# DLRM tower: gather release, index prefetch, pair loads and the MLP interleaving rescheduled across all five engines

A Trainium2 kernel in raw Bass, reviewed for correctness before it was run.

## The reference

~~~python
import numpy as np
import jax
import jax.numpy as jnp
def _softmax(x, axis=-1):
    return jax.nn.softmax(x, axis=axis)
def _gelu(x):
    return jax.nn.gelu(x, approximate=True)
def _silu(x):
    return jax.nn.silu(x)
def _sigmoid(x):
    return jax.nn.sigmoid(x)
def _layernorm(x, axis=-1, eps=1e-05):
    m = jnp.mean(x, axis=axis, keepdims=True)
    v = jnp.var(x, axis=axis, keepdims=True)
    return (x - m) / jnp.sqrt(v + eps)
def _scatter_add(tgt, idx, src, axis=0):
    return tgt.at[idx].add(src)
def _segment_sum(src, seg, n):
    return jax.ops.segment_sum(src, seg, n)
kernel_name = 'mk_dlrm_tower_d1_rec_r8_6264ca'
def setup_inputs(seed: int=0):
    np.random.seed(seed)
    _w = jnp.asarray
    def _rec_inputs():
        import jax
        import jax.numpy as jnp
        _tk = jax.random.key(seed)
        dense_ctx = jax.random.normal(jax.random.fold_in(_tk, 190), (2048, 16), jnp.float32)
        ids = jnp.stack([jax.random.randint(jax.random.fold_in(_tk, 200 + f), (2048,), 0, v, jnp.int32) for f, v in enumerate([12500, 1250, 1250, 12500, 12500, 1250, 1250, 1000, 1000, 12500, 125000, 1250, 12500, 12500, 12500, 12500, 1000, 1000, 1000, 1000, 1250, 1000, 1000, 1250, 1000, 1250, 1000])], axis=1)
        tbl_0 = 0.05 * jax.random.normal(jax.random.fold_in(_tk, 500 + 0), (12500, 128), jnp.float32)
        tbl_1 = 0.05 * jax.random.normal(jax.random.fold_in(_tk, 500 + 1), (1250, 128), jnp.float32)
        tbl_2 = 0.05 * jax.random.normal(jax.random.fold_in(_tk, 500 + 2), (1250, 128), jnp.float32)
        tbl_3 = 0.05 * jax.random.normal(jax.random.fold_in(_tk, 500 + 3), (12500, 128), jnp.float32)
        tbl_4 = 0.05 * jax.random.normal(jax.random.fold_in(_tk, 500 + 4), (12500, 128), jnp.float32)
        tbl_5 = 0.05 * jax.random.normal(jax.random.fold_in(_tk, 500 + 5), (1250, 128), jnp.float32)
        tbl_6 = 0.05 * jax.random.normal(jax.random.fold_in(_tk, 500 + 6), (1250, 128), jnp.float32)
        tbl_7 = 0.05 * jax.random.normal(jax.random.fold_in(_tk, 500 + 7), (1000, 128), jnp.float32)
        tbl_8 = 0.05 * jax.random.normal(jax.random.fold_in(_tk, 500 + 8), (1000, 128), jnp.float32)
        tbl_9 = 0.05 * jax.random.normal(jax.random.fold_in(_tk, 500 + 9), (12500, 128), jnp.float32)
        tbl_10 = 0.05 * jax.random.normal(jax.random.fold_in(_tk, 500 + 10), (125000, 128), jnp.float32)
        tbl_11 = 0.05 * jax.random.normal(jax.random.fold_in(_tk, 500 + 11), (1250, 128), jnp.float32)
        tbl_12 = 0.05 * jax.random.normal(jax.random.fold_in(_tk, 500 + 12), (12500, 128), jnp.float32)
        tbl_13 = 0.05 * jax.random.normal(jax.random.fold_in(_tk, 500 + 13), (12500, 128), jnp.float32)
        tbl_14 = 0.05 * jax.random.normal(jax.random.fold_in(_tk, 500 + 14), (12500, 128), jnp.float32)
        tbl_15 = 0.05 * jax.random.normal(jax.random.fold_in(_tk, 500 + 15), (12500, 128), jnp.float32)
        tbl_16 = 0.05 * jax.random.normal(jax.random.fold_in(_tk, 500 + 16), (1000, 128), jnp.float32)
        tbl_17 = 0.05 * jax.random.normal(jax.random.fold_in(_tk, 500 + 17), (1000, 128), jnp.float32)
        tbl_18 = 0.05 * jax.random.normal(jax.random.fold_in(_tk, 500 + 18), (1000, 128), jnp.float32)
        tbl_19 = 0.05 * jax.random.normal(jax.random.fold_in(_tk, 500 + 19), (1000, 128), jnp.float32)
        tbl_20 = 0.05 * jax.random.normal(jax.random.fold_in(_tk, 500 + 20), (1250, 128), jnp.float32)
        tbl_21 = 0.05 * jax.random.normal(jax.random.fold_in(_tk, 500 + 21), (1000, 128), jnp.float32)
        tbl_22 = 0.05 * jax.random.normal(jax.random.fold_in(_tk, 500 + 22), (1000, 128), jnp.float32)
        tbl_23 = 0.05 * jax.random.normal(jax.random.fold_in(_tk, 500 + 23), (1250, 128), jnp.float32)
        tbl_24 = 0.05 * jax.random.normal(jax.random.fold_in(_tk, 500 + 24), (1000, 128), jnp.float32)
        tbl_25 = 0.05 * jax.random.normal(jax.random.fold_in(_tk, 500 + 25), (1250, 128), jnp.float32)
        tbl_26 = 0.05 * jax.random.normal(jax.random.fold_in(_tk, 500 + 26), (1000, 128), jnp.float32)
        _rk = jax.random.fold_in(_tk, 7)
        W_top1 = 0.0521996 * jax.random.normal(jax.random.fold_in(_tk, 801), (367, 512), jnp.float32)
        W_top2 = 0.0441942 * jax.random.normal(jax.random.fold_in(_tk, 802), (512, 256), jnp.float32)
        W_top3 = 0.0625 * jax.random.normal(jax.random.fold_in(_tk, 803), (256, 1), jnp.float32)
        b_top1 = jnp.zeros((512,), jnp.float32)
        b_top2 = jnp.zeros((256,), jnp.float32)
        return (dense_ctx, ids, tbl_0, tbl_1, tbl_2, tbl_3, tbl_4, tbl_5, tbl_6, tbl_7, tbl_8, tbl_9, tbl_10, tbl_11, tbl_12, tbl_13, tbl_14, tbl_15, tbl_16, tbl_17, tbl_18, tbl_19, tbl_20, tbl_21, tbl_22, tbl_23, tbl_24, tbl_25, tbl_26, W_top1, b_top1, W_top2, b_top2, W_top3)
    dense_ctx, ids, tbl_0, tbl_1, tbl_2, tbl_3, tbl_4, tbl_5, tbl_6, tbl_7, tbl_8, tbl_9, tbl_10, tbl_11, tbl_12, tbl_13, tbl_14, tbl_15, tbl_16, tbl_17, tbl_18, tbl_19, tbl_20, tbl_21, tbl_22, tbl_23, tbl_24, tbl_25, tbl_26, W_top1, b_top1, W_top2, b_top2, W_top3 = _rec_inputs()
    def _L0_rec_setup():
        import jax, jax.numpy as jnp
        import numpy as np
        B, F, D = (2048, 27, 128)
        _TRIL_I, _TRIL_J = np.tril_indices(F, k=-1)
        key = jax.random.key(seed)
        features = jax.random.normal(key, (B, F, D), dtype=jnp.float32)
        return {'features': features}
    _L0_rec_all = _L0_rec_setup()
    _L0_rec_in = {k: v for k, v in _L0_rec_all.items() if k in ()}
    del _L0_rec_all
    return {'dense_ctx': dense_ctx, 'ids': ids, 'tbl_0': tbl_0, 'tbl_1': tbl_1, 'tbl_2': tbl_2, 'tbl_3': tbl_3, 'tbl_4': tbl_4, 'tbl_5': tbl_5, 'tbl_6': tbl_6, 'tbl_7': tbl_7, 'tbl_8': tbl_8, 'tbl_9': tbl_9, 'tbl_10': tbl_10, 'tbl_11': tbl_11, 'tbl_12': tbl_12, 'tbl_13': tbl_13, 'tbl_14': tbl_14, 'tbl_15': tbl_15, 'tbl_16': tbl_16, 'tbl_17': tbl_17, 'tbl_18': tbl_18, 'tbl_19': tbl_19, 'tbl_20': tbl_20, 'tbl_21': tbl_21, 'tbl_22': tbl_22, 'tbl_23': tbl_23, 'tbl_24': tbl_24, 'tbl_25': tbl_25, 'tbl_26': tbl_26, 'W_top1': W_top1, 'b_top1': b_top1, 'W_top2': W_top2, 'b_top2': b_top2, 'W_top3': W_top3}
def reference(dense_ctx, ids, tbl_0, tbl_1, tbl_2, tbl_3, tbl_4, tbl_5, tbl_6, tbl_7, tbl_8, tbl_9, tbl_10, tbl_11, tbl_12, tbl_13, tbl_14, tbl_15, tbl_16, tbl_17, tbl_18, tbl_19, tbl_20, tbl_21, tbl_22, tbl_23, tbl_24, tbl_25, tbl_26, W_top1, b_top1, W_top2, b_top2, W_top3):
    import jax
    import jax.numpy as jnp
    def _L0_rec_ref(features):
        import jax, jax.numpy as jnp
        import numpy as np
        B, F, D = (2048, 27, 128)
        _TRIL_I, _TRIL_J = np.tril_indices(F, k=-1)
        xactions = jnp.einsum('bfd,bgd->bfg', features, features)
        activations = xactions[:, _TRIL_I, _TRIL_J]
        return activations
    e = jnp.stack([tbl_0[ids[:, 0]], tbl_1[ids[:, 1]], tbl_2[ids[:, 2]], tbl_3[ids[:, 3]], tbl_4[ids[:, 4]], tbl_5[ids[:, 5]], tbl_6[ids[:, 6]], tbl_7[ids[:, 7]], tbl_8[ids[:, 8]], tbl_9[ids[:, 9]], tbl_10[ids[:, 10]], tbl_11[ids[:, 11]], tbl_12[ids[:, 12]], tbl_13[ids[:, 13]], tbl_14[ids[:, 14]], tbl_15[ids[:, 15]], tbl_16[ids[:, 16]], tbl_17[ids[:, 17]], tbl_18[ids[:, 18]], tbl_19[ids[:, 19]], tbl_20[ids[:, 20]], tbl_21[ids[:, 21]], tbl_22[ids[:, 22]], tbl_23[ids[:, 23]], tbl_24[ids[:, 24]], tbl_25[ids[:, 25]], tbl_26[ids[:, 26]]], axis=1)
    z = _L0_rec_ref(e)
    z = z.reshape(z.shape[0], -1)
    h = jnp.concatenate([z, dense_ctx], axis=1)
    h = jnp.maximum(h @ W_top1 + b_top1, 0.0)
    h = jnp.maximum(h @ W_top2 + b_top2, 0.0)
    y = h @ W_top3
    return y
_drawn_inputs = setup_inputs
def setup_inputs(seed=0):
    import zlib
    import numpy as np
    out = dict(_drawn_inputs(seed))
    spreads = {'b_top1': (0.0, 0.1), 'b_top2': (0.0, 0.1)}
    factors = {}
    for name, (base, spread) in spreads.items():
        noise = np.random.default_rng([zlib.crc32(name.encode()), seed]).standard_normal(out[name].shape)
        drawn = base * np.exp(spread * noise) if base else spread * noise
        out[name] = jnp.asarray(drawn.astype(out[name].dtype))
    for name, factor in factors.items():
        out[name] = (out[name] * factor).astype(out[name].dtype)
    return out
~~~

## The kernel before

This version passed the check below.

~~~python
import concourse.bass as bass
from concourse import mybir
from contextlib import ExitStack
VOCAB = [12500, 1250, 1250, 12500, 12500, 1250, 1250, 1000, 1000, 12500, 125000, 1250, 12500, 12500,
         12500, 12500, 1000, 1000, 1000, 1000, 1250, 1000, 1000, 1250, 1000, 1250, 1000]
F = len(VOCAB)
D = 128
SAMPLES = 2048
DENSE = 16
H1, H2 = 512, 256
P = 128
BLOCK = 256
BLOCKS = SAMPLES // BLOCK
HALVES = BLOCK // P
CHUNKS = 8
PICKED = [f for f in range(F) if VOCAB[f] == 1000][:9]
GATHERED = [f for f in range(F) if f not in PICKED]
ROWS = 1000 // CHUNKS
PLACES = GATHERED + PICKED
NG, NP = len(GATHERED), len(PICKED)
ROWS_T = F + NP
GROUP = 3
GROUPS = NG // GROUP
TBANKS = HALVES * GROUPS
PBANKS = (NP + 1) // 2
ONEHOTS = 4
QUADS = 4
SPAN = BLOCK // QUADS
HSPAN = P // QUADS
FILL = 16
GBANKS = BLOCK // (QUADS * FILL)
RING = (F - 1) // 2
WRAPPED = F + RING
ZCHUNKS = 3
AROWS = F // ZCHUNKS
ZROWS = AROWS * RING
DROWS = [0, 5, 11]
DFROM = [0, 0, 5]
N1, N2 = H1 // P, H2 // P
def pair_rows():
    rows = []
    for c in range(ZCHUNKS):
        for k in range(1, RING + 1):
            for a in range(c * AROWS, (c + 1) * AROWS):
                i, j = PLACES[a], PLACES[(a + k) % F]
                i, j = max(i, j), min(i, j)
                rows.append(i * (i - 1) // 2 + j)
    return rows
def row_of(place, p):
    return NP + place if p else F - 1 - place
def dlrm_tower(nc, ids_g, ids_p, tables, dense_t, w1_pairs, w1_dense, b1, w2, b2, w3, out):
    f32, f32r = mybir.dt.float32, mybir.dt.float32r
    i32, f16 = mybir.dt.int32, mybir.dt.float16
    ALU = mybir.AluOpType
    ACT = mybir.ActivationFunctionType
    ctx = ExitStack()
    with ctx:
        def sb(name, shape, dt):
            return ctx.enter_context(nc.sbuf_tensor(name, shape, dt))
        def pb(name):
            return ctx.enter_context(nc.psum_tensor(name, [P, 512], f32))
        def sem(name):
            return ctx.enter_context(nc.semaphore(name))
        idx = sb("idx", [P, 2, HALVES, NG], i32)
        emb = sb("emb", [P, 2, HALVES, NG, D], f32)
        emb_t = sb("emb_t", [P, ROWS_T, BLOCK], f32)
        parts = sb("parts", [ROWS, NP, 2, CHUNKS, D], f32r)
        ids_wide = sb("ids_wide", [ROWS, 2, 2 * BLOCK], i32)
        ids_half = sb("ids_half", [ROWS, 2, 2 * BLOCK], f16)
        row_int = sb("row_int", [P, CHUNKS], i32)
        row_no = sb("row_no", [P, CHUNKS], f32)
        onehot = sb("onehot", [ROWS, ONEHOTS, 2 * BLOCK], f32r)
        ident = sb("ident", [P, P], f32)
        gram = sb("gram", [P, F, SPAN], f32)
        z = sb("z", [P, ZCHUNKS, BLOCK], f32)
        z_parts = sb("z_parts", [P, 2, ZCHUNKS, BLOCK], f32r)
        w1_parts = sb("w1_parts", [P, 2, ZCHUNKS, H1], f32r)
        w2_parts = sb("w2_parts", [P, 2, N1, H2], f32r)
        w3_sb = sb("w3_sb", [P, N2], f32)
        b1_sb = sb("b1_sb", [P, N1], f32)
        b2_sb = sb("b2_sb", [P, N2], f32)
        hid = sb("hid", [P, 2, BLOCK], f32)
        hid1_parts = sb("hid1_parts", [P, 2, N1, BLOCK], f32r)
        y_sb = sb("y_sb", [P, BLOCKS, HALVES], f32)
        stage = emb_t[0:ROWS, NP:F].rearrange("p f s -> p (f s)")
        STAGES = (F - NP) * BLOCK // (CHUNKS * D)
        w1_stage = emb_t[:, F:ROWS_T].rearrange("p f s -> p (f s)")
        w2_stage = gram[:].rearrange("p f s -> p (f s)")
        gram_dram = nc.dram_tensor("gram_dram", (2, QUADS, 32, WRAPPED, SPAN), f32, kind="Internal").ap()
        p_turn = [pb(f"p_turn{i}") for i in range(2)]
        p_pick = [pb(f"p_pick{i}") for i in range(2)]
        p_gram = [pb(f"p_gram{i}") for i in range(2)]
        p_mlp = [pb(f"p_mlp{i}") for i in range(2)]
        table_in = [sem(f"table_in{i}") for i in range(STAGES)]
        weights_in = sem("weights_in")
        idx_in = [sem(f"idx_in{i}") for i in range(2)]
        wide_in = [sem(f"wide_in{i}") for i in range(2)]
        gathers_begun = sem("gathers_begun")
        gathered = [[[sem(f"gathered{p}{h}{g}") for g in range(GROUPS)] for h in range(HALVES)]
                    for p in range(2)]
        z_in = sem("z_in")
        ident_zeroed = sem("ident_zeroed")
        ident_made = sem("ident_made")
        rows_counted = sem("rows_counted")
        rows_known = sem("rows_known")
        gram_zeroed = sem("gram_zeroed")
        table_high = sem("table_high")
        table_split = sem("table_split")
        weight_high = sem("weight_high")
        weight_split = sem("weight_split")
        ids_halved = sem("ids_halved")
        onehot_made = sem("onehot_made")
        onehot_used = sem("onehot_used")
        picked_copied = sem("picked_copied")
        turned = sem("turned")
        turned_copied = sem("turned_copied")
        gram_done = sem("gram_done")
        gram_copied = sem("gram_copied")
        gram_stored = sem("gram_stored")
        z_high = sem("z_high")
        z_split = sem("z_split")
        sum1_done = sem("sum1_done")
        hid1_out = sem("hid1_out")
        hid1_high = sem("hid1_high")
        hid1_split = sem("hid1_split")
        sum2_done = sem("sum2_done")
        hid2_out = sem("hid2_out")
        y_done = sem("y_done")
        y_copied = sem("y_copied")
        y_stored = sem("y_stored")
        WEIGHT_LOADS = ZCHUNKS + 2 + 4
        WEIGHT_PIECES = ZCHUNKS + 1
        Z_LOADS = ZCHUNKS * QUADS + 2
        ZK = [ZROWS + d for d in DROWS]
        def before(b, p, u):
            return b - 1, 1 - p, (u + p - 1)
        def after(b, p, u):
            return b + 1, 1 - p, (u + p)
        def embeddings(p, place, n, sample, samples):
            step = row_of(1, p) - row_of(0, p)
            return bass.AP(emb_t, row_of(place, p) * BLOCK + sample,
                           [[ROWS_T * BLOCK, P], [step * BLOCK, n]] + ([[1, samples]] if samples > 1 else []))
        def is_(b, n):
            return isinstance(b, int) and b == n
        def blocks(eng, step):
            step(0, 0, 0)
            with eng.Fori(0, BLOCKS // 2 - 1) as i:
                step(i * 2 + 1, 1, i)
                step(i * 2 + 2, 0, i + 1)
            step(BLOCKS - 1, 1, BLOCKS // 2 - 1)
        def tables_of(w):
            return range(2 * w, min(2 * w + 2, NP))
        GROUP_PAIRS = [range(g, g + 2) for g in range(0, GROUPS, 2)]
        block = ctx.enter_context(nc.Block())
        @block.sync
        def _(sp):
            def load_idx(b, p):
                sp.dma_start(idx[:, p], ids_g[bass.ds(b, 1)].rearrange("o p h g -> (o p) h g"))\
                    .then_inc(idx_in[p], 16)
            def load_wide(b, p, w):
                n = len(tables_of(w))
                sp.dma_start(ids_wide[:, (p + w) % 2, 0:n * BLOCK],
                             ids_p[bass.ds(b, 1), 2 * w:2 * w + n].rearrange("o n s -> o (n s)")
                             .broadcast_to([ROWS, n * BLOCK])).then_inc(wide_in[(p + w) % 2], 16)
            def load_table(n):
                if n >= STAGES:
                    sp.wait_ge(table_split, n - STAGES + 1)
                sp.dma_start(stage[:, n % STAGES * CHUNKS * D:(n % STAGES + 1) * CHUNKS * D],
                             tables[PICKED[n]].rearrange("(p c) d -> p (c d)", c=CHUNKS))\
                    .then_inc(table_in[n % STAGES], 16)
            load_idx(0, 0)
            load_idx(1, 1)
            for w in range(PBANKS):
                if w >= 2:
                    sp.wait_ge(ids_halved, w - 1)
                load_wide(0, 0, w)
                for n in tables_of(w):
                    load_table(n)
            for c in range(ZCHUNKS):
                sp.dma_start(w1_stage[0:ZROWS, c * H1:(c + 1) * H1], w1_pairs[c * ZROWS:(c + 1) * ZROWS, :])\
                    .then_inc(weights_in, 16)
                if DROWS[c]:
                    sp.dma_start(w1_stage[ZROWS:ZK[c], c * H1:(c + 1) * H1],
                                 w1_dense[DFROM[c]:DFROM[c] + DROWS[c], :]).then_inc(weights_in, 16)
            sp.dma_start(w2_stage[:, 0:N1 * H2].rearrange("p (k n) -> p k n", k=N1),
                         w2.rearrange("(k p) n -> p k n", p=P)).then_inc(weights_in, 16)
            with nc.allow_non_contiguous_dma(reason="small vectors, one value per partition"):
                sp.dma_start(w3_sb[:], w3.rearrange("(k p) o -> p (k o)", p=P)).then_inc(weights_in, 16)
                sp.dma_start(b1_sb[:], b1.rearrange("(k p) -> p k", p=P)).then_inc(weights_in, 16)
                sp.dma_start(b2_sb[:], b2.rearrange("(k p) -> p k", p=P)).then_inc(weights_in, 16)
            for w in range(2):
                sp.wait_ge(ids_halved, PBANKS + w - 1)
                load_wide(1, 1, w)
            def step(b, p, u):
                if not is_(b, BLOCKS - 1):
                    for w in range(2, PBANKS + 2):
                        sp.wait_ge(ids_halved, (b + 1) * PBANKS + (w - 1))
                        if w < PBANKS:
                            load_wide(b + 1, 1 - p, w)
                        else:
                            load_wide(b + 2, p, w - PBANKS)
                    sp.wait_ge(turned, (b + 1) * TBANKS)
                    load_idx(b + 2, p)
                sp.wait_ge(gram_copied, (b + 1) * GBANKS)
                rows = gram_dram[p].rearrange("q a b s -> (q a) b s")
                sp.dma_start(rows[:, 0:F], gram[:]).then_inc(gram_stored, 16)
                sp.dma_start(rows[:, F:WRAPPED], gram[:, 0:RING]).then_inc(gram_stored, 16)
                sp.wait_ge(gram_stored, (b + 1) * 32)
                if is_(b, BLOCKS - 1):
                    sp.wait_ge(z_split, b * ZCHUNKS)
                for c in range(ZCHUNKS):
                    for q in range(QUADS):
                        a = c * AROWS
                        at = a if p else F - 1 - a
                        step = WRAPPED if p else -WRAPPED
                        pairs = bass.AP(gram_dram.tensor,
                                        (((p * QUADS + q) * 32 + at) * WRAPPED + a + 1) * SPAN,
                                        [[SPAN, RING], [(step + 1) * SPAN, AROWS], [1, SPAN]])
                        sp.dma_start(z[0:ZROWS, c, q * SPAN:(q + 1) * SPAN], pairs).then_inc(z_in, 16)
                    if DROWS[c]:
                        sp.dma_start(z[ZROWS:ZK[c], c],
                                     dense_t[DFROM[c]:DFROM[c] + DROWS[c], bass.ds(b, 1), :]
                                     .rearrange("d o s -> d (o s)")).then_inc(z_in, 16)
            blocks(sp, step)
            sp.wait_ge(idx_in[0], 16 * (BLOCKS // 2 + 1))
            for w in range(2):
                sp.wait_ge(wide_in[w], 16 * (BLOCKS * PBANKS // 2 + 1))
            sp.wait_ge(y_copied, BLOCKS + 1)
            sp.dma_start(out, y_sb[:].rearrange("p b h -> p (b h)")).then_inc(y_stored, 16)
            sp.wait_ge(y_stored, 16)
        @block.gpsimd
        def _(pool):
            pool.iota(row_int[:], pattern=[[1, CHUNKS]], base=0, channel_multiplier=CHUNKS)\
                .then_inc(rows_counted, 1)
            pool.memset(ident[:], 0.0).then_inc(ident_zeroed, 1)
            pool.wait_ge(ident_zeroed, 1)
            pool.affine_select(out=ident[:], in_=ident[:], compare_op=ALU.not_equal, fill=1.0, base=0,
                               pattern=[[-1, P]], channel_multiplier=1).then_inc(ident_made, 1)
            def step(b, p, u):
                pool.wait_ge(idx_in[p], (u + 1) * 16)
                pool.sem_inc(gathers_begun, 1)
                for h in range(HALVES):
                    for g in range(NG):
                        pool.indirect_dma_start(
                            emb[:, p, h, g], None, tables[GATHERED[g]],
                            bass.IndirectOffsetOnAxis(idx[:, p, h, g:g + 1], 0),
                        ).then_inc(gathered[p][h][g // GROUP], 16)
            blocks(pool, step)
        @block.tensor
        def _(pe):
            def turn(b, p, u, h, groups):
                for g in groups:
                    r = h * GROUPS + g
                    pe.wait_ge(gathered[p][h][g], (u + 1) * (16 * GROUP))
                    if not (is_(b, 0) and r < 2):
                        pe.wait_ge(turned_copied, b * TBANKS + (r - 1))
                    for k in range(GROUP):
                        last = pe.transpose(p_turn[r % 2][:, k * P:(k + 1) * P],
                                            emb[:, p, h, g * GROUP + k], ident[:])
                    last.then_inc(turned, 1)
            def grams(b, p, h):
                pe.wait_ge(turned_copied, b * TBANKS + (h + 1) * GROUPS)
                if h == 0:
                    pe.wait_ge(picked_copied, (b + 1) * PBANKS)
                for part in range(HSPAN // FILL):
                    v = h * (HSPAN // FILL) + part
                    if not (is_(b, 0) and v < 2):
                        pe.wait_ge(gram_copied, b * GBANKS + (v - 1))
                    for k in range(FILL):
                        for q in range(QUADS):
                            s = h * P + q * HSPAN + part * FILL + k
                            e = emb_t[:, 0 if p == 0 else NP:F if p == 0 else ROWS_T, s]
                            last = pe.matmul(p_gram[v % 2][32 * q:32 * q + F, k * F:(k + 1) * F],
                                             e, e, start=True, stop=True)
                    last.then_inc(gram_done, 1)
            def pick(b, p, u, w):
                if is_(b, 0):
                    pe.wait_ge(table_split, tables_of(w)[-1] + 1)
                if not (is_(b, 0) and w < 2):
                    pe.wait_ge(picked_copied, b * PBANKS + (w - 1))
                for c in range(CHUNKS):
                    pe.wait_ge(onehot_made, b * (CHUNKS * PBANKS) + (CHUNKS * w + c + 1))
                    for n in tables_of(w):
                        cols = slice(n % 2 * BLOCK, (n % 2 + 1) * BLOCK)
                        for part in range(2):
                            last = pe.matmul(p_pick[(p + w) % 2][:, cols], parts[:, n, part, c],
                                             onehot[:, c % ONEHOTS, cols],
                                             start=c == 0 and part == 0 and n % 2 == 0,
                                             stop=c == CHUNKS - 1 and part == 1, skip_group_check=True)
                    last.then_inc(onehot_used, 1)
            def layer1(b, p, u):
                pe.wait_ge(z_split, (b + 1) * ZCHUNKS)
                for n in range(N1):
                    if n == 0:
                        pe.wait_ge(y_copied, b + 1)
                    elif n >= 2:
                        pe.wait_ge(hid1_out, b * N1 + (n - 1))
                    for c in range(ZCHUNKS):
                        for wp, zp in ((0, 0), (0, 1), (1, 0)):
                            last = pe.matmul(p_mlp[n % 2][:, 0:BLOCK],
                                             w1_parts[0:ZK[c], wp, c, n * P:(n + 1) * P],
                                             z_parts[0:ZK[c], zp, c], start=c == 0 and wp == zp == 0,
                                             stop=c == ZCHUNKS - 1 and wp == 1)
                    last.then_inc(sum1_done, 1)
            def layer2(b):
                pe.wait_ge(hid1_split, (b + 1) * N1)
                for m in range(N2):
                    for n in range(N1):
                        for wp, hp in ((0, 0), (0, 1), (1, 0)):
                            last = pe.matmul(p_mlp[m][:, 0:BLOCK], w2_parts[:, wp, n, m * P:(m + 1) * P],
                                             hid1_parts[:, hp, n], start=n == 0 and wp == hp == 0,
                                             stop=n == N1 - 1 and wp == 1)
                    last.then_inc(sum2_done, 1)
            def layer3(b):
                pe.wait_ge(hid2_out, (b + 1) * N2)
                for s in range(HALVES):
                    for m in range(N2):
                        last = pe.matmul(p_mlp[0][:, s:s + 1], hid[:, m, s * P:(s + 1) * P],
                                         w3_sb[:, m:m + 1], start=m == 0, stop=m == N2 - 1)
                last.then_inc(y_done, 1)
            def step(b, p, u):
                nxt, old = after(b, p, u), before(b, p, u)
                if is_(b, BLOCKS - 1):
                    for h in range(HALVES):
                        turn(b, p, u, h, range(GROUPS))
                        grams(b, p, h)
                    layer1(*old)
                    layer2(old[0])
                    layer3(old[0])
                    return
                has_old = not is_(b, 0)
                for k in range(3):
                    turn(b, p, u, 0, GROUP_PAIRS[k])
                    pick(*nxt, k)
                grams(b, p, 0)
                if has_old:
                    layer1(*old)
                turn(b, p, u, 1, GROUP_PAIRS[0])
                if has_old:
                    layer2(old[0])
                pick(*nxt, 3)
                turn(b, p, u, 1, GROUP_PAIRS[1])
                if has_old:
                    layer3(old[0])
                pick(*nxt, 4)
                turn(b, p, u, 1, GROUP_PAIRS[2])
                grams(b, p, 1)
            pe.wait_ge(ident_made, 1)
            pe.wait_ge(gram_zeroed, 1)
            for w in range(PBANKS):
                pick(0, 0, 0, w)
            pe.wait_ge(weight_split, WEIGHT_PIECES)
            blocks(pe, step)
            layer1(BLOCKS - 1, 1, 0)
            layer2(BLOCKS - 1)
            layer3(BLOCKS - 1)
        @block.scalar
        def _(act):
            def halve_ids(b, p, u, w):
                cols = slice(0, len(tables_of(w)) * BLOCK)
                s = (p + w) % 2
                act.wait_ge(wide_in[s], u * (16 * PBANKS) + 16 * ((PBANKS * p + w) // 2 + 1))
                act.activation(ids_half[:, s, cols], ids_wide[:, s, cols], ACT.Copy).then_inc(ids_halved, 1)
            def copy_picked(b, p, w):
                n = tables_of(w)
                act.wait_ge(onehot_used, b * (CHUNKS * PBANKS) + CHUNKS * (w + 1))
                act.activation(embeddings(p, NG + n[0], len(n), 0, BLOCK),
                               p_pick[(p + w) % 2][:, 0:len(n) * BLOCK].rearrange("p (n s) -> p n s", s=BLOCK),
                               ACT.Copy).then_inc(picked_copied, 1)
            def copy_turned(b, p, h, groups):
                for g in groups:
                    r = h * GROUPS + g
                    act.wait_ge(turned, b * TBANKS + (r + 1))
                    act.activation(embeddings(p, g * GROUP, GROUP, h * P, P),
                                   p_turn[r % 2][:, 0:GROUP * P].rearrange("p (k s) -> p k s", k=GROUP),
                                   ACT.Copy).then_inc(turned_copied, 1)
            def copy_gram(b, p, h):
                for part in range(HSPAN // FILL):
                    v = h * (HSPAN // FILL) + part
                    act.wait_ge(gram_done, b * GBANKS + (v + 1))
                    if v == 0 and not is_(b, 0):
                        act.wait_ge(gram_stored, b * 32)
                    columns = bass.AP(gram, (0 if p else F - 1) * SPAN + v * FILL,
                                      [[F * SPAN, P], [SPAN if p else -SPAN, F], [1, FILL]])
                    act.activation(columns, p_gram[v % 2][:, 0:FILL * F].rearrange("p (k f) -> p f k", f=F),
                                   ACT.Copy)\
                        .then_inc(gram_copied, 1)
            def high_of_z(b):
                act.wait_ge(z_in, (b + 1) * (16 * Z_LOADS))
                if is_(b, BLOCKS - 1):
                    act.wait_ge(sum1_done, b * N1)
                for c in range(ZCHUNKS):
                    act.activation(z_parts[0:ZK[c], 0, c], z[0:ZK[c], c], ACT.Copy).then_inc(z_high, 1)
            def layer1_out(b):
                for n in range(N1):
                    act.wait_ge(sum1_done, b * N1 + (n + 1))
                    if n >= 2:
                        act.wait_ge(hid1_split, b * N1 + (n - 1))
                    act.activation(hid[:, n % 2], p_mlp[n % 2][:, 0:BLOCK], ACT.Relu, bias=b1_sb[:, n:n + 1])\
                        .then_inc(hid1_out, 1)
                    act.wait_ge(hid1_out, b * N1 + (n + 1))
                    act.activation(hid1_parts[:, 0, n], hid[:, n % 2], ACT.Copy).then_inc(hid1_high, 1)
            def layer2_out(b):
                for m in range(N2):
                    act.wait_ge(sum2_done, b * N2 + (m + 1))
                    act.activation(hid[:, m], p_mlp[m][:, 0:BLOCK], ACT.Relu, bias=b2_sb[:, m:m + 1])\
                        .then_inc(hid2_out, 1)
            for w in range(PBANKS):
                for n in tables_of(w):
                    act.wait_ge(table_in[n % STAGES], 16 * (n // STAGES + 1))
                    act.activation(parts[:, n, 0].rearrange("p c d -> p (c d)"),
                                   stage[:, n % STAGES * CHUNKS * D:(n % STAGES + 1) * CHUNKS * D], ACT.Copy)\
                        .then_inc(table_high, 1)
                    if n == 2 * w:
                        if w >= 2:
                            copy_picked(0, 0, w - 2)
                        halve_ids(0, 0, 0, w)
            act.wait_ge(weights_in, 16 * WEIGHT_LOADS)
            for c in range(ZCHUNKS):
                act.activation(w1_parts[0:ZK[c], 0, c], w1_stage[0:ZK[c], c * H1:(c + 1) * H1], ACT.Copy)\
                    .then_inc(weight_high, 1)
            act.activation(w2_parts[:, 0].rearrange("p k n -> p (k n)"), w2_stage[:, 0:N1 * H2], ACT.Copy)\
                .then_inc(weight_high, 1)
            for w in range(PBANKS - 2, PBANKS):
                copy_picked(0, 0, w)
            act.wait_ge(table_split, NP)
            act.wait_ge(weight_split, WEIGHT_PIECES)
            def step(b, p, u):
                nxt, old = after(b, p, u), before(b, p, u)
                if is_(b, BLOCKS - 1):
                    for h in range(HALVES):
                        copy_turned(b, p, h, range(GROUPS))
                        copy_gram(b, p, h)
                    high_of_z(old[0])
                    layer1_out(old[0])
                    layer2_out(old[0])
                    return
                has_old = not is_(b, 0)
                halve_ids(*nxt, 0)
                for k in range(3):
                    copy_turned(b, p, 0, GROUP_PAIRS[k])
                    if k == 0:
                        halve_ids(*nxt, 1)
                    copy_picked(nxt[0], nxt[1], k)
                    halve_ids(*nxt, k + 2)
                copy_gram(b, p, 0)
                if has_old:
                    high_of_z(old[0])
                    layer1_out(old[0])
                copy_turned(b, p, 1, GROUP_PAIRS[0])
                if has_old:
                    layer2_out(old[0])
                copy_picked(nxt[0], nxt[1], 3)
                copy_turned(b, p, 1, GROUP_PAIRS[1])
                copy_picked(nxt[0], nxt[1], 4)
                copy_turned(b, p, 1, GROUP_PAIRS[2])
                copy_gram(b, p, 1)
            blocks(act, step)
            high_of_z(BLOCKS - 1)
            layer1_out(BLOCKS - 1)
            layer2_out(BLOCKS - 1)
        @block.vector
        def _(dve):
            def make(b, p, w, chunks):
                cols = slice(0, len(tables_of(w)) * BLOCK)
                if chunks[0] == 0:
                    dve.wait_ge(ids_halved, b * PBANKS + (w + 1))
                for c in chunks:
                    if not (is_(b, 0) and w == 0 and c < ONEHOTS):
                        dve.wait_ge(onehot_used, b * (CHUNKS * PBANKS) + (CHUNKS * w + c - ONEHOTS + 1))
                    dve.tensor_scalar(onehot[:, c % ONEHOTS, cols], ids_half[:, (p + w) % 2, cols],
                                      row_no[0:ROWS, c:c + 1], None, ALU.is_equal).then_inc(onehot_made, 1)
            early, late = range(0, ONEHOTS), range(ONEHOTS, CHUNKS)
            def low_of_z(b):
                dve.wait_ge(z_high, (b + 1) * ZCHUNKS)
                for c in range(ZCHUNKS):
                    dve.tensor_tensor(z_parts[0:ZK[c], 1, c], z[0:ZK[c], c],
                                      z_parts[0:ZK[c], 0, c].bitcast(f32), ALU.subtract).then_inc(z_split, 1)
            def low_of_hid1(b):
                for n in range(N1):
                    dve.wait_ge(hid1_high, b * N1 + (n + 1))
                    dve.tensor_tensor(hid1_parts[:, 1, n], hid[:, n % 2], hid1_parts[:, 0, n].bitcast(f32),
                                      ALU.subtract).then_inc(hid1_split, 1)
            def copy_y(b):
                dve.wait_ge(y_done, b + 1)
                dve.tensor_copy(y_sb[:, bass.ds(b, 1)].rearrange("p o h -> p (o h)"),
                                p_mlp[0][:, 0:HALVES]).then_inc(y_copied, 1)
            dve.memset(y_sb[:], 0.0).then_inc(y_copied, 1)
            dve.memset(p_gram[0][:], 0.0)
            dve.memset(p_gram[1][:], 0.0).then_inc(gram_zeroed, 1)
            dve.wait_ge(rows_counted, 1)
            dve.tensor_copy(row_no[:], row_int[:]).then_inc(rows_known, 1)
            dve.wait_ge(rows_known, 1)
            for w in range(PBANKS):
                for n in tables_of(w):
                    dve.wait_ge(table_high, n + 1)
                    dve.tensor_tensor(parts[:, n, 1].rearrange("p c d -> p (c d)"),
                                      stage[:, n % STAGES * CHUNKS * D:(n % STAGES + 1) * CHUNKS * D],
                                      parts[:, n, 0].rearrange("p c d -> p (c d)").bitcast(f32),
                                      ALU.subtract).then_inc(table_split, 1)
                make(0, 0, w, range(CHUNKS))
            dve.wait_ge(weight_high, WEIGHT_PIECES)
            for c in range(ZCHUNKS):
                dve.tensor_tensor(w1_parts[0:ZK[c], 1, c], w1_stage[0:ZK[c], c * H1:(c + 1) * H1],
                                  w1_parts[0:ZK[c], 0, c].bitcast(f32), ALU.subtract).then_inc(weight_split, 1)
            dve.tensor_tensor(w2_parts[:, 1].rearrange("p k n -> p (k n)"), w2_stage[:, 0:N1 * H2],
                              w2_parts[:, 0].rearrange("p k n -> p (k n)").bitcast(f32),
                              ALU.subtract).then_inc(weight_split, 1)
            def step(b, p, u):
                nxt, nxt_p, _ = after(b, p, u)
                old, _, _ = before(b, p, u)
                more, has_old = not is_(b, BLOCKS - 1), not is_(b, 0)
                if more:
                    for w in range(3):
                        make(nxt, nxt_p, w, range(CHUNKS))
                    make(nxt, nxt_p, 3, early)
                if has_old:
                    low_of_z(old)
                    low_of_hid1(old)
                if more:
                    make(nxt, nxt_p, 3, late)
                    make(nxt, nxt_p, 4, early)
                if has_old:
                    copy_y(old)
                if more:
                    make(nxt, nxt_p, 4, late)
            blocks(dve, step)
            low_of_z(BLOCKS - 1)
            low_of_hid1(BLOCKS - 1)
            copy_y(BLOCKS - 1)
def kernel(**inputs):
    import numpy as _np
    import concourse.bacc as _bacc
    from concourse import mybir as _mybir
    from concourse.bass_utils import run_bass_kernel_spmd as _run
    nc = _bacc.Bacc("TRN2", target_bir_lowering=False, num_devices=1)
    given = {n: _np.asarray(a) for n, a in inputs.items()}
    padded = _np.concatenate([given["ids"], _np.zeros((BLOCK, F), given["ids"].dtype)])
    laid = {
        "ids_g": padded[:, GATHERED].reshape(BLOCKS + 1, HALVES, P, NG).transpose(0, 2, 1, 3),
        "ids_p": padded[:, PICKED].reshape(BLOCKS + 1, BLOCK, NP).transpose(0, 2, 1),
        "dense_t": given["dense_ctx"].reshape(BLOCKS, HALVES, QUADS, HSPAN, DENSE)
        .transpose(4, 0, 2, 1, 3).reshape(DENSE, BLOCKS, BLOCK),
        "w1_pairs": given["W_top1"][pair_rows()],
        "w1_dense": given["W_top1"][F * (F - 1) // 2:],
        "b1": given["b_top1"], "w2": given["W_top2"], "b2": given["b_top2"], "w3": given["W_top3"],
    }
    laid |= {f"tbl_{f}": given[f"tbl_{f}"] for f in range(F)}
    arrays, ap = {}, {}
    for name, a in laid.items():
        a = _np.ascontiguousarray(a)
        arrays[f"in_{name}"] = a
        ap[name] = nc.dram_tensor(f"in_{name}", a.shape, _mybir.dt.from_np(a.dtype), kind="ExternalInput").ap()
    out = nc.dram_tensor("out_y", (P, BLOCKS * HALVES), _mybir.dt.float32, kind="ExternalOutput").ap()
    dlrm_tower(nc, ap["ids_g"], ap["ids_p"], [ap[f"tbl_{f}"] for f in range(F)], ap["dense_t"],
               ap["w1_pairs"], ap["w1_dense"], ap["b1"], ap["w2"], ap["b2"], ap["w3"], out)
    y = _run(nc, [arrays], core_ids=[0]).results[0]["out_y"]
    y = y.reshape(QUADS // HALVES, HALVES, HSPAN, BLOCKS, HALVES).transpose(3, 1, 4, 0, 2)
    return _np.ascontiguousarray(y.reshape(SAMPLES, 1))
~~~

## The change

The change lets the gathers for a block start as soon as the half of the embedding buffer they overwrite has been transposed. Index rows are prefetched once the previous gathers of that parity have consumed theirs. The sync queue no longer stalls on the Gram store's round trip, because the pair loads for one block are issued during the next block's step. TensorE, ScalarE and VectorE interleave the previous block's MLP differently with the current block's transposes and one-hot picks, so that each engine has work while another layer finishes.

~~~diff
--- before.py
+++ after.py
@@ -95,8 +95,9 @@
         weights_in = sem("weights_in")
         idx_in = [sem(f"idx_in{i}") for i in range(2)]
         wide_in = [sem(f"wide_in{i}") for i in range(2)]
         gathers_begun = sem("gathers_begun")
+        rows_named = sem("rows_named")
         gathered = [[[sem(f"gathered{p}{h}{g}") for g in range(GROUPS)] for h in range(HALVES)]
                     for p in range(2)]
         z_in = sem("z_in")
         ident_zeroed = sem("ident_zeroed")
@@ -190,25 +191,10 @@
                 sp.dma_start(b2_sb[:], b2.rearrange("(k p) -> p k", p=P)).then_inc(weights_in, 16)
             for w in range(2):
                 sp.wait_ge(ids_halved, PBANKS + w - 1)
                 load_wide(1, 1, w)
-            def step(b, p, u):
-                if not is_(b, BLOCKS - 1):
-                    for w in range(2, PBANKS + 2):
-                        sp.wait_ge(ids_halved, (b + 1) * PBANKS + (w - 1))
-                        if w < PBANKS:
-                            load_wide(b + 1, 1 - p, w)
-                        else:
-                            load_wide(b + 2, p, w - PBANKS)
-                    sp.wait_ge(turned, (b + 1) * TBANKS)
-                    load_idx(b + 2, p)
-                sp.wait_ge(gram_copied, (b + 1) * GBANKS)
-                rows = gram_dram[p].rearrange("q a b s -> (q a) b s")
-                sp.dma_start(rows[:, 0:F], gram[:]).then_inc(gram_stored, 16)
-                sp.dma_start(rows[:, F:WRAPPED], gram[:, 0:RING]).then_inc(gram_stored, 16)
+            def load_z(b, p):
                 sp.wait_ge(gram_stored, (b + 1) * 32)
-                if is_(b, BLOCKS - 1):
-                    sp.wait_ge(z_split, b * ZCHUNKS)
                 for c in range(ZCHUNKS):
                     for q in range(QUADS):
                         a = c * AROWS
                         at = a if p else F - 1 - a
@@ -220,9 +206,34 @@
                     if DROWS[c]:
                         sp.dma_start(z[ZROWS:ZK[c], c],
                                      dense_t[DFROM[c]:DFROM[c] + DROWS[c], bass.ds(b, 1), :]
                                      .rearrange("d o s -> d (o s)")).then_inc(z_in, 16)
+            def wide_ahead(b, p, w):
+                sp.wait_ge(ids_halved, (b + 1) * PBANKS + (w - 1))
+                if w < PBANKS:
+                    load_wide(b + 1, 1 - p, w)
+                else:
+                    load_wide(b + 2, p, w - PBANKS)
+            def step(b, p, u):
+                more, has_old = not is_(b, BLOCKS - 1), not is_(b, 0)
+                if more:
+                    sp.wait_ge(rows_named, b + 1)
+                    load_idx(b + 2, p)
+                    wide_ahead(b, p, 2)
+                    wide_ahead(b, p, 3)
+                if has_old:
+                    old, old_p, _ = before(b, p, u)
+                    load_z(old, old_p)
+                if more:
+                    for w in range(4, PBANKS + 2):
+                        wide_ahead(b, p, w)
+                sp.wait_ge(gram_copied, (b + 1) * GBANKS)
+                rows = gram_dram[p].rearrange("q a b s -> (q a) b s")
+                sp.dma_start(rows[:, 0:F], gram[:]).then_inc(gram_stored, 16)
+                sp.dma_start(rows[:, F:WRAPPED], gram[:, 0:RING]).then_inc(gram_stored, 16)
             blocks(sp, step)
+            sp.wait_ge(z_split, (BLOCKS - 1) * ZCHUNKS)
+            load_z(BLOCKS - 1, 1)
             sp.wait_ge(idx_in[0], 16 * (BLOCKS // 2 + 1))
             for w in range(2):
                 sp.wait_ge(wide_in[w], 16 * (BLOCKS * PBANKS // 2 + 1))
             sp.wait_ge(y_copied, BLOCKS + 1)
@@ -237,14 +248,17 @@
             pool.affine_select(out=ident[:], in_=ident[:], compare_op=ALU.not_equal, fill=1.0, base=0,
                                pattern=[[-1, P]], channel_multiplier=1).then_inc(ident_made, 1)
             def step(b, p, u):
                 pool.wait_ge(idx_in[p], (u + 1) * 16)
-                pool.sem_inc(gathers_begun, 1)
                 for h in range(HALVES):
+                    if not is_(b, 0):
+                        pool.wait_ge(turned, b * TBANKS + (h - 1) * GROUPS)
+                    pool.sem_inc(gathers_begun, 1)
                     for g in range(NG):
                         pool.indirect_dma_start(
                             emb[:, p, h, g], None, tables[GATHERED[g]],
                             bass.IndirectOffsetOnAxis(idx[:, p, h, g:g + 1], 0),
+                            engine_sem=rows_named if h == HALVES - 1 and g == NG - 1 else None,
                         ).then_inc(gathered[p][h][g // GROUP], 16)
             blocks(pool, step)
         @block.tensor
         def _(pe):
@@ -332,20 +346,21 @@
                 for k in range(3):
                     turn(b, p, u, 0, GROUP_PAIRS[k])
                     pick(*nxt, k)
                 grams(b, p, 0)
+                turn(b, p, u, 1, GROUP_PAIRS[0])
+                pick(*nxt, 3)
                 if has_old:
                     layer1(*old)
-                turn(b, p, u, 1, GROUP_PAIRS[0])
+                turn(b, p, u, 1, GROUP_PAIRS[1])
                 if has_old:
                     layer2(old[0])
-                pick(*nxt, 3)
-                turn(b, p, u, 1, GROUP_PAIRS[1])
-                if has_old:
-                    layer3(old[0])
                 pick(*nxt, 4)
                 turn(b, p, u, 1, GROUP_PAIRS[2])
+                if has_old:
+                    layer3(old[0])
                 grams(b, p, 1)
+            pe.sem_inc(turned, TBANKS)
             pe.wait_ge(ident_made, 1)
             pe.wait_ge(gram_zeroed, 1)
             for w in range(PBANKS):
                 pick(0, 0, 0, w)
@@ -369,9 +384,9 @@
                                ACT.Copy).then_inc(picked_copied, 1)
             def copy_turned(b, p, h, groups):
                 for g in groups:
                     r = h * GROUPS + g
-                    act.wait_ge(turned, b * TBANKS + (r + 1))
+                    act.wait_ge(turned, (b + 1) * TBANKS + (r + 1))
                     act.activation(embeddings(p, g * GROUP, GROUP, h * P, P),
                                    p_turn[r % 2][:, 0:GROUP * P].rearrange("p (k s) -> p k s", k=GROUP),
                                    ACT.Copy).then_inc(turned_copied, 1)
             def copy_gram(b, p, h):
@@ -443,16 +458,17 @@
                         halve_ids(*nxt, 1)
                     copy_picked(nxt[0], nxt[1], k)
                     halve_ids(*nxt, k + 2)
                 copy_gram(b, p, 0)
+                copy_turned(b, p, 1, GROUP_PAIRS[0])
                 if has_old:
                     high_of_z(old[0])
+                copy_picked(nxt[0], nxt[1], 3)
+                if has_old:
                     layer1_out(old[0])
-                copy_turned(b, p, 1, GROUP_PAIRS[0])
+                copy_turned(b, p, 1, GROUP_PAIRS[1])
                 if has_old:
                     layer2_out(old[0])
-                copy_picked(nxt[0], nxt[1], 3)
-                copy_turned(b, p, 1, GROUP_PAIRS[1])
                 copy_picked(nxt[0], nxt[1], 4)
                 copy_turned(b, p, 1, GROUP_PAIRS[2])
                 copy_gram(b, p, 1)
             blocks(act, step)
@@ -515,16 +531,17 @@
                         make(nxt, nxt_p, w, range(CHUNKS))
                     make(nxt, nxt_p, 3, early)
                 if has_old:
                     low_of_z(old)
-                    low_of_hid1(old)
                 if more:
                     make(nxt, nxt_p, 3, late)
                     make(nxt, nxt_p, 4, early)
                 if has_old:
-                    copy_y(old)
+                    low_of_hid1(old)
                 if more:
                     make(nxt, nxt_p, 4, late)
+                if has_old:
+                    copy_y(old)
             blocks(dve, step)
             low_of_z(BLOCKS - 1)
             low_of_hid1(BLOCKS - 1)
             copy_y(BLOCKS - 1)
~~~

## The check

The check is the build for the chip, then a run in the instruction-level simulator with its race detector on. The run must end, and the outputs must be finite and agree with the reference within bounds. The ways it can end:

A. it passes
B. a data race: two accesses to the same memory (SBUF, PSUM or DRAM) that nothing orders, a PSUM bank conflict among them
C. a semaphore race: a wait that different increments can meet, or an increment or clear that is not ordered with a wait and can change what the wait sees
D. deadlock or hang: instructions wait on each other for ever, whether the build finds the cycle, the simulator stops, or the run times out
E. NaN or inf turns up in an output or on the way
F. wrong values: finite, but they differ from the reference by more than the check allows
G. a read of memory that was never written or still holds another tile's data, or an access out of bounds
H. the build refuses the kernel: no space, an operand or instruction that the hardware rules do not allow, or a check of the builder such as low-precision accumulation
I. the chip stops the program with an error

## The review, before the run

**Count of `turned`.** `pe.sem_inc(turned, TBANKS)` adds 12 before any transpose, so after group r of block b the count is 12 + 12b + r + 1. ScalarE's `(b + 1) * TBANKS + (r + 1)` matches this. Every increment comes from TensorE in program order, and the sequencer increment stands first.

**`emb` reuse.** A gather for block b, half h overwrites what block b-2 transposed. That half is finished at 12 + 12(b-2) + 6(h+1) = 12b + 6(h-1), which is exactly `b * TBANKS + (h - 1) * GROUPS`. Block 1 waits for 6 and 12, both met by the initial 12. Block 2 waits for 18 and 24. The same wait means TensorE has already passed its `gathered[p][h][g]` waits, so increments from two blocks cannot mix.

**`idx` reuse.** This place deserves the least trust. `load_idx(b + 2, p)` now follows `sp.wait_ge(rows_named, b + 1)`, fed by `engine_sem` on only the last of 36 gathers. It is safe if that semaphore rises by one when Pool has read the indices, and if the earlier gathers have read theirs by then. The Trainium skill's "GPSIMD Engine Reference" says an instruction completes when all eight cores are done and each core takes instructions in turn. Completion of the last gather therefore covers the earlier ones. Had the index read been charged to the DMA itself, the overwrite would be a race. For `idx_in`, the next load follows Pool's wait for the previous one. Parity 0 receives five loads, matching the final wait for 80.

**`z` reuse.** `load_z(b-1)` runs in step b after `gram_stored >= b * 32`, hence after all of `copy_gram(b-1)`. Before its last `copy_gram`, ScalarE's step b-1 did `high_of_z(b-2)` and `layer1_out(b-2)`. The latter waits on `sum1_done`, which needs `z_split` from VectorE. Both readers of the old `z` are therefore finished. In the last step `copy_gram` comes before `high_of_z(6)`, and `sp.wait_ge(z_split, (BLOCKS - 1) * ZCHUNKS)` = 21 closes that gap. `z_in` still gains 14 × 16 per block.

**`gram` and `gram_dram`.** ScalarE waits `gram_stored >= b * 32` before rewriting `gram`. The store of block b+2 reuses the DRAM half read by `load_z(b)`. It follows `gram_copied`, which follows `high_of_z(b)`, which waited for those loads. For block 7 the needed loads are block 5's, consumed in step 6. `load_z(old, old_p)` passes the matching parity.

**Deadlock.** In step b, SP needs block b's gathers issued, which needs block b-2's transposes. It then needs halves 0 and 1 of block b+1, and then block b-1's stores. None of these needs a later SP command. `load_z(b-1)` precedes the `gram_copied` wait that depends on it.

ScalarE does `high_of_z`, VectorE does `low_of_z` then `make(3, late)`, and TensorE's pick 3 finishes. ScalarE's `copy_picked` 3 and `layer1_out` follow. `make(4, early)` needs `onehot_used` only through pick 3, which precedes `layer1`, so `low_of_hid1` is reachable. `make(4, late)` follows it, and pick 4 is placed after `layer2`. `layer3` precedes `copy_y`. No cycle was found, including at steps 0 and 7.

**PSUM and MLP buffers.** `layer1` n=0 waits `y_copied`, n≥2 waits `hid1_out`, and `layer2` waits for all four `hid1_split`. `layer3` waits `hid2_out`. `hid`, `hid1_parts` and `z_parts` keep their order through those waits and the ones on `z_high`, `z_split`, `sum1_done`, `hid1_high` and `sum2_done`. The interposed turns and picks use other banks.

**`ids_half`, `ids_wide`, `onehot`.** `copy_picked(k)` still precedes `halve_ids(k + 2)`, picks 3 and 4 are copied before the next block's halves 0 and 1, and the SP wait values are unchanged.

**`emb_t`.** The shared gathered rows are rewritten only after a transpose that follows the earlier Grams on TensorE.

**Numerics and shapes.** No operand, access pattern, start flag or dtype changes. One semaphore is added. `engine_sem` as an accepted argument is the only build doubt.

Chances: A 80%, B 7%, C 4%, D 3%, E 0.5%, F 1%, G 1%, H 3%, I 0.5%.

Forecast: A

## The result

The version failed with a data race.

~~~text
RaceCondition: Single-core race (core 0)
WRITE(idx) without proper synchronization with prior op READ(idx) that updates gathered000 to 16, but this WRITE only waited on gathered000 >= 0. The current op is SDMA packets on HWDGE queue of SP (qSPDynamicHW) engines 0,1,2,3,4,5,6,7,8,9,10,11,12,13,14,15 (#27 on engine 0).
Prior Instruction I-331 :  PL DMACopy out=[dt.float32@emb_set:[[9216, 128], [1, 128]]] in=[dt.float32@in_tbl_0_set:[[128, 12500], [1, 128]], dt.int32@idx_set:[[72, 128], [1, 1]], R[Pool_last_index_329]] queue=qPoolDynamic mode=Copy oob_is_err=True cce_op=AluOpType.bypass single_packet=False ant_dge_precooked=False  update:S[gathered000]+=16
Current Instruction I-90 :  SP DMACopy wait:S[rows_named]>=1 out=[dt.int32@idx_set:[[72, 128], [1, 36]]] in=[dt.int32@in_ids_g_set+9216:[[36, 128], [1, 36]]] queue=qSPDynamicHW mode=Copy oob_is_err=True cce_op=AluOpType.bypass single_packet=False ant_dge_precooked=True  update:S[idx_in0]+=16
~~~

## The repair

A later version passed the same check. Against the failing version:

~~~diff
--- before.py
+++ after.py
@@ -93,10 +93,9 @@
         p_mlp = [pb(f"p_mlp{i}") for i in range(2)]
         table_in = [sem(f"table_in{i}") for i in range(STAGES)]
         weights_in = sem("weights_in")
-        idx_in = [sem(f"idx_in{i}") for i in range(2)]
+        idx_in = [[sem(f"idx_in{p}{h}") for h in range(HALVES)] for p in range(2)]
         wide_in = [sem(f"wide_in{i}") for i in range(2)]
         gathers_begun = sem("gathers_begun")
-        rows_named = sem("rows_named")
         gathered = [[[sem(f"gathered{p}{h}{g}") for g in range(GROUPS)] for h in range(HALVES)]
                     for p in range(2)]
         z_in = sem("z_in")
@@ -155,9 +154,9 @@
         block = ctx.enter_context(nc.Block())
         @block.sync
         def _(sp):
-            def load_idx(b, p):
-                sp.dma_start(idx[:, p], ids_g[bass.ds(b, 1)].rearrange("o p h g -> (o p) h g"))\
-                    .then_inc(idx_in[p], 16)
+            def load_idx(b, p, h):
+                sp.dma_start(idx[:, p, h], ids_g[bass.ds(b, 1), h].rearrange("o p g -> (o p) g"))\
+                    .then_inc(idx_in[p][h], 16)
             def load_wide(b, p, w):
                 n = len(tables_of(w))
                 sp.dma_start(ids_wide[:, (p + w) % 2, 0:n * BLOCK],
@@ -169,8 +168,9 @@
                 sp.dma_start(stage[:, n % STAGES * CHUNKS * D:(n % STAGES + 1) * CHUNKS * D],
                              tables[PICKED[n]].rearrange("(p c) d -> p (c d)", c=CHUNKS))\
                     .then_inc(table_in[n % STAGES], 16)
-            load_idx(0, 0)
-            load_idx(1, 1)
+            load_idx(0, 0, 0)
+            load_idx(0, 0, 1)
+            load_idx(1, 1, 0)
             for w in range(PBANKS):
                 if w >= 2:
                     sp.wait_ge(ids_halved, w - 1)
@@ -216,14 +216,17 @@
             def step(b, p, u):
                 more, has_old = not is_(b, BLOCKS - 1), not is_(b, 0)
                 if more:
-                    sp.wait_ge(rows_named, b + 1)
-                    load_idx(b + 2, p)
+                    if has_old:
+                        sp.wait_ge(turned, b * TBANKS)
+                    load_idx(b + 1, 1 - p, 1)
                     wide_ahead(b, p, 2)
                     wide_ahead(b, p, 3)
                 if has_old:
                     old, old_p, _ = before(b, p, u)
                     load_z(old, old_p)
                 if more:
+                    sp.wait_ge(turned, b * TBANKS + GROUPS)
+                    load_idx(b + 2, p, 0)
                     for w in range(4, PBANKS + 2):
                         wide_ahead(b, p, w)
                 sp.wait_ge(gram_copied, (b + 1) * GBANKS)
@@ -233,7 +236,7 @@
             blocks(sp, step)
             sp.wait_ge(z_split, (BLOCKS - 1) * ZCHUNKS)
             load_z(BLOCKS - 1, 1)
-            sp.wait_ge(idx_in[0], 16 * (BLOCKS // 2 + 1))
+            sp.wait_ge(idx_in[0][0], 16 * (BLOCKS // 2 + 1))
             for w in range(2):
                 sp.wait_ge(wide_in[w], 16 * (BLOCKS * PBANKS // 2 + 1))
             sp.wait_ge(y_copied, BLOCKS + 1)
@@ -248,16 +251,13 @@
             pool.affine_select(out=ident[:], in_=ident[:], compare_op=ALU.not_equal, fill=1.0, base=0,
                                pattern=[[-1, P]], channel_multiplier=1).then_inc(ident_made, 1)
             def step(b, p, u):
-                pool.wait_ge(idx_in[p], (u + 1) * 16)
                 for h in range(HALVES):
-                    if not is_(b, 0):
-                        pool.wait_ge(turned, b * TBANKS + (h - 1) * GROUPS)
+                    pool.wait_ge(idx_in[p][h], (u + 1) * 16)
                     pool.sem_inc(gathers_begun, 1)
                     for g in range(NG):
                         pool.indirect_dma_start(
                             emb[:, p, h, g], None, tables[GATHERED[g]],
                             bass.IndirectOffsetOnAxis(idx[:, p, h, g:g + 1], 0),
-                            engine_sem=rows_named if h == HALVES - 1 and g == NG - 1 else None,
                         ).then_inc(gathered[p][h][g // GROUP], 16)
             blocks(pool, step)
         @block.tensor
@@ -359,7 +359,6 @@
                 if has_old:
                     layer3(old[0])
                 grams(b, p, 1)
-            pe.sem_inc(turned, TBANKS)
             pe.wait_ge(ident_made, 1)
             pe.wait_ge(gram_zeroed, 1)
             for w in range(PBANKS):
@@ -385,7 +384,7 @@
             def copy_turned(b, p, h, groups):
                 for g in groups:
                     r = h * GROUPS + g
-                    act.wait_ge(turned, (b + 1) * TBANKS + (r + 1))
+                    act.wait_ge(turned, b * TBANKS + (r + 1))
                     act.activation(embeddings(p, g * GROUP, GROUP, h * P, P),
                                    p_turn[r % 2][:, 0:GROUP * P].rearrange("p (k s) -> p k s", k=GROUP),
                                    ACT.Copy).then_inc(turned_copied, 1)
@@ -554,7 +553,7 @@
     given = {n: _np.asarray(a) for n, a in inputs.items()}
     padded = _np.concatenate([given["ids"], _np.zeros((BLOCK, F), given["ids"].dtype)])
     laid = {
-        "ids_g": padded[:, GATHERED].reshape(BLOCKS + 1, HALVES, P, NG).transpose(0, 2, 1, 3),
+        "ids_g": padded[:, GATHERED].reshape(BLOCKS + 1, HALVES, P, NG),
         "ids_p": padded[:, PICKED].reshape(BLOCKS + 1, BLOCK, NP).transpose(0, 2, 1),
         "dense_t": given["dense_ctx"].reshape(BLOCKS, HALVES, QUADS, HSPAN, DENSE)
         .transpose(4, 0, 2, 1, 3).reshape(DENSE, BLOCKS, BLOCK),
~~~

## Which parts matter

Each of these was run through the same check:

- only the part of the repair at lines 158 to 173 (from `def load_idx(b, p):`) of the failing version: was refused by the build ("AssertionError: in_.size() = 36, out.size() = 2304 in_.shape = (2, 18), out.shape = (128, 18) /   line 573, in kernel: dlrm_tower(nc, ap["ids_g"], ap["ids_p"], [ap[f"tbl_{f}"] for f in range(F)], ap["dense_t"], /   line 156, in dlrm_tower: @block.sync")
- only the part of the repair at lines 260 to 362 (from `engine_sem=rows_named if h == HALVES - 1 and g == NG - 1 else None,`) of the failing version: deadlocked ("DeadlockException: Deadlock detected! / simulate(): machine quiescent with 23 timeline(s) still parked — deadlock: /   core 0 I-1054: parked on DeviceAcquire { device: Engine { engine: PE, component: WAIT_STAGE }, role: OTHER, parts: DeviceParts { mask: 65535, mode: 0 } }")
- only the part of the repair at lines 388 to 557 (from `act.wait_ge(turned, (b + 1) * TBANKS + (r + 1))`) of the failing version: failed with a data race ("PsumBankConflict: PSUM bank conflict (core 0): Activation READ(p_turn0) and the earlier PE WRITE(p_turn0) both use PSUM bank 0, partitions 0-31, and nothing orders them: the earlier instruction is PE instruction #147 and engine Activation is only synchronized with PE instructions through #144. Two engines may not access one 2048-byte PSUM bank within the same 32-partition quadrant at the same time, reads included and whether or not their bytes overlap (here partitions 0-127 on PE and 0-127 on Activation): the bank is one single-ported RAM per partition a")
- the repair without its part at lines 388 to 557 (from `act.wait_ge(turned, (b + 1) * TBANKS + (r + 1))`) of the failing version: was refused by the build ("AssertionError: in_.size() = 36, out.size() = 2304 in_.shape = (2, 18), out.shape = (128, 18) /   line 571, in kernel: dlrm_tower(nc, ap["ids_g"], ap["ids_p"], [ap[f"tbl_{f}"] for f in range(F)], ap["dense_t"], /   line 155, in dlrm_tower: @block.sync")

## Why

The fault is the guard on the index prefetch. In the SP step, `sp.wait_ge(rows_named, b + 1)` stands before `load_idx(b + 2, p)`, which rewrites all of `idx[:, p]`. All 36 gathers of block b read that buffer. Only the last of them carries the new semaphore: `engine_sem=rows_named if h == HALVES - 1 and g == NG - 1 else None`. The other 35 signal only through `.then_inc(gathered[p][h][g // GROUP], 16)`, and SP had waited on nothing that follows from block b's counts on those semaphores.

The message can be located by arithmetic. One block of `in_ids_g` holds 128 × 2 × 18 = 4608 values, so the offset 9216 is block 2, and `wait:S[rows_named]>=1` is b = 0. The write is therefore `load_idx(2, 0)`, issued in step 0. The read has no offset in `emb` or `idx`, takes table 0, and brings `gathered000` to 16. It is block 0's gather with p = 0, h = 0, g = 0, the first of the 36.

The checker assigns the read of `idx` to that DMA, whose finish is known by `gathered000 >= 16`. SP's known value is 0. `rows_named >= 1`, raised by a different gather, did not raise it.

The version before used `sp.wait_ge(turned, (b + 1) * TBANKS)`. `turned` rises only after TensorE has waited on the full `gathered` counts, so that guard went through the DMA completions.

The repair returns to that chain. It splits `idx` by half. `load_idx(b + 2, p, 0)` waits for `turned` at `b * TBANKS + GROUPS`, meaning block b's half 0 is transposed. `load_idx(b + 1, 1 - p, 1)` waits for `b * TBANKS`, meaning block b-1 is fully transposed. Each transpose follows its gathers' completion, so every reader of the rewritten half has finished. This orders the accesses and does not merely quiet the check.

The rest is bookkeeping. `idx_in[p][h]` now also implies that the `emb` half is free, because its load was issued behind the transposes that emptied it. That lets Pool's own wait on `turned` go, and with it the seed `pe.sem_inc(turned, TBANKS)` and ScalarE's offset of 12.

The partial runs show these pieces must move together:
- Lines 388 to 557 alone removed the offset (and changed the layout of `ids_g`) but kept the seed. ScalarE's waits were then met 12 early, and it read `p_turn0` against TensorE's write.
- Lines 260 to 362 alone removed `rows_named`'s only increment and the seed, and deadlocked. In code order TensorE transposes groups 0 and 1, then at group 2 waits for `turned_copied` to reach 1. ScalarE's first copy waits for `turned` at 13, while TensorE has given 2. SP also waits for `rows_named` for ever. The message as printed names no semaphore; it shows I-1054 parked on PE's wait stage.
- The two refusals are shape errors. `ids_g[bass.ds(b, 1), h]` needs the new layout without the transpose, which is in lines 388 to 557.

No run isolates the new SP waits.

A smaller repair, not run, would drop `rows_named` and place `load_idx(b + 2, p)` after the last `wide_ahead` loop, behind `sp.wait_ge(turned, (b + 2) * TBANKS)`, which counts the seed of 12. It must not stay at the head of the step. Block b's half 1 comes partly after `layer1(*old)` on TensorE, which needs the `load_z` that SP would issue later.

The evidence does not settle whether `engine_sem` covers even its own gather's index read, nor whether one on every gather would satisfy the checker.

## On a chip

This is not settled by anything shown. The Trainium skill's "GPSIMD Engine Reference" says Q7 cores build the descriptors, which suggests that indices are consumed early, but no page states when an indirect DMA reads its indices or when `engine_sem` fires. If an index read were still outstanding when the prefetch landed, a gather would silently fetch rows for the wrong block.

## The review in hindsight

The review found the right place: it called `idx` reuse the one that "deserves the least trust" and wrote "Had the index read been charged to the DMA itself, the overwrite would be a race." That is what the checker did, yet B was given 7%.

The step that went wrong is "Completion of the last gather therefore covers the earlier ones." It took a rule about Pool instructions finishing on the cores and applied it to DMAs, which finish later and on their own semaphores. It also assumed, without a line to show it, that `rows_named` rises only once the indices have been read.

The code showed the gap before any run. Each gather names `idx[:, p, h, g:g + 1]` as an operand and ends in `.then_inc(gathered[p][h][g // GROUP], 16)`. 35 of the 36 have no `engine_sem`, and no wait that SP had passed by then rested on block b's `gathered` counts. The removed line, `sp.wait_ge(turned, (b + 1) * TBANKS)`, was the one that did. The doubt was a condition stated and then not closed by a line of code.

The count of `turned` and the coupling of the seed with ScalarE's offset were worked out correctly.

## What to carry to other kernels

When a change lets a buffer be rewritten earlier, list every reader of the old contents and find, for each, the semaphore that marks its completion. Then check that the writer's wait follows from all of them. An indirect DMA reads its index tile as well as its table, and this checker holds that read open until the gather's own completion count. A signal on the last DMA of a series did not stand for the earlier ones here. The Trainium skill's "DMA: Bandwidth & Descriptors" likewise names the completion semaphore, at its full count, as the ordering between DMAs that a kernel author has.
